# A change to a kernel

A Trainium2 kernel in raw Bass. Each change is traced through the code before it is run; then its result is given, and at the end why.

## The inputs

From the reference program:

~~~python
kernel_name = 'mk_gnn_preln_d2_gnn_r8_1e8d78'
~~~

The reference program's inputs, by name, type and shape:

~~~text
x: float32 [3750, 256]
src: int32 [120000]
dst: int32 [120000]
edge_type_8: int32 [120000]
L0_gnn_conv_weights: float32 [8, 4, 256, 64]
L0_gnn_attn_l: float32 [8, 4, 64]
L0_gnn_attn_r: float32 [8, 4, 64]
L0_gnn_h_bias: float32 [256]
L1_gnn_basis: float32 [4, 256, 256]
L1_gnn_comp: float32 [8, 4]
L1_gnn_loop_w: float32 [256, 256]
L1_gnn_h_bias: float32 [256]
L1_gnn_ln_gamma: float32 [256]
L1_gnn_ln_beta: float32 [256]
~~~

## The kernel

This version passes the check below. Parts that the changes do not touch are left out, as marked.

~~~python
from contextlib import ExitStack
import concourse.bass as bass
import numpy as np
from concourse import mybir
N, E, D, NREL, NH, HD = 3750, 120000, 256, 8, 4, 64
NB = 30
TAIL = N - (NB - 1) * 128
PAIRS = (E + NB * 255) // 256
CH = 2 * PAIRS
G = 32
KT = -(-CH // 128)
PAD = KT * 128 - CH
GROUPS = [(PAD, G - PAD)] + [(k, G) for k in range(G, KT * 128, G)]
ER, EC = 125, 960
PARTS = (slice(0, 112), slice(112, ER))
EP = E + 128
ROW0 = D + NH
FAR = 1048576.0
NEG = -1e30
CUT = 1e31
BIG = float(2.0**100)
F32, I32, BF16, FR = mybir.dt.float32, mybir.dt.int32, mybir.dt.bfloat16, mybir.dt.float32r
UPPER = -4096
ND = 5
CUTS = 15
TURN = 22
ALU = mybir.AluOpType
ACT = mybir.ActivationFunctionType
AX = mybir.AxisListType.X
VE, SE = mybir.EngineType.DVE, mybir.EngineType.Activation
def program(nc, x, src, dst, et, w0, al, ar, hb0, basis, comp, loopw, hb1, gam, bet, out):
    tab0 = nc.dram_tensor("tab0", [NB * 128 * NREL, ROW0], F32).ap()
    tab1 = nc.dram_tensor("tab1", [NB * 128 * NREL, D], F32).ap()
    w1d = [nc.dram_tensor(f"w1d{i}", [128, 2, 2304], F32).ap() for i in range(2)]
    sdst = nc.dram_tensor("sdst", [EP, 1], F32).ap()
    skey = nc.dram_tensor("skey", [EP, 1], F32).ap()
    okey = nc.dram_tensor("okey", [E], F32).ap()
    place = nc.dram_tensor("place", [N, 1], F32).ap()
    dlt = nc.dram_tensor("dlt", [KT * 128, 128], BF16).ap()
    typ = nc.dram_tensor("typ", [KT * 128, 128], BF16).ap()
    qd = nc.dram_tensor("qd", [KT * 128, 127], F32).ap()
    maskd = nc.dram_tensor("maskd", [6, KT, 4, 4, G], F32).ap()
    rtot = nc.dram_tensor("rtot", [ER], F32).ap()
    ctx = ExitStack()
    with ctx:
        def sb(name, shape, dt=F32):
            return ctx.enter_context(nc.sbuf_tensor(name, shape, dt))
        def sem(name):
            return ctx.enter_context(nc.semaphore(name))
        def over(name, shape, dt, at):
            return nc.alloc_sbuf_tensor_at(name, shape, dt, offset=at)[tuple(slice(None) for _ in shape)]
        X = sb("X", [128, NB, D])
        acc_at = nc.sbuf_base
        ACC = sb("ACC", [128, NB * ROW0])
        z_at = nc.sbuf_base
        Z = sb("Z", [128, 2 * G * ROW0])
        FE = Z[:, :].rearrange("p (s k f) -> p s k f", s=2, f=ROW0)
        ST = [Z[:, a:a + 2 * NREL * ROW0].rearrange("p (s r f) -> p s r f", s=2, f=ROW0) for a in (0, G * ROW0)]
        z0 = 2 * NREL * ROW0
        W0 = Z[:, z0:z0 + 4096].rearrange("p (c n) -> p c n", c=2)
        BAS = Z[:, z0 + 4096:z0 + 6144].rearrange("p (c b o) -> p c b o", c=2, b=4)
        PRD = Z[:, z0 + 6144:z0 + 8192]
        oh_at = nc.sbuf_base
        OHZ = sb("OHZ", [128, 2 * G * 128])
        OH = OHZ[:, :].rearrange("p (s k d) -> p s k d", s=2, d=128)
        ERB = ACC[:, 6656:6656 + NB * 32]
        DLB = OHZ[:, G * 128:].bitcast(BF16).rearrange("p (s k e) -> p s k e", s=2, e=128)
        ALR = (OHZ[:, 4800:6848], Z[:, z0 + 4096:z0 + 6144])
        DN, SN, TN, KN, JN = (OHZ[0:ER, EC * i:EC * (i + 1)] for i in range(5))
        TK = OHZ[:, 4800:5824].rearrange("p (t e) -> p t e", e=128)
        TL = OHZ[:, 5824:6848].rearrange("p (t e) -> p t e", e=128)
        H = OHZ[:, 6848:7360].rearrange("p (s f) -> p s f", s=2)
        H1 = OHZ[:, 6144:6912].rearrange("p (s f) -> p s f", s=3)
        MR = OHZ[0:48, 7360:7872].rearrange("p (g h k) -> p g h k", g=4, h=4)
# ... lines 75 to 77 left out
        DL = sb("DL", [128, KT * 128], BF16)
        KI = sb("KI", [128, KT * 128], I32)
        TD = sb("TD", [128, KT, 128])
        TY = TD[:, :, :].rearrange("p t e -> p (t e)").bitcast(BF16).rearrange("p (s c) -> p s c", s=2)
        iob = sb("iob", [128, 128])
        IDX = sb("IDX", [128, 130])
        before, ident, after = IDX[:, 0:128], IDX[:, 1:129], IDX[:, 2:130]
# ... lines 85 to 90 left out
        WH = (over("wh0", [128, 2, 2048], FR, acc_at), over("wh1", [128, 2, 2048], FR, z_at + 4 * 4160))
        WX = (over("wx0", [128, 2, 2048], FR, z_at + 4 * z0 + 32768), over("wx1", [128, 2, 2048], FR, z_at))
        WL = (over("wlh", [128, 2, 256], FR, oh_at + 4 * 4608), over("wlx", [128, 2, 256], FR, oh_at + 4 * 5120))
        HX = (over("hx0", [128, 2, 2, 256], FR, acc_at + 16384), over("hx1", [128, 2, 2, 256], FR, z_at + 4 * 12480))
        HXA = over("hxa", [128, 2, ND, 256], FR, dl_at)
        ELB = sb("ELB", [128, ND, 32])
        HM = [t[:, a:a + 512].rearrange("p (s f) -> p s f", s=2) for t, a in ((ACC, 5120), (OHZ, 5632))]
        MT = ACC[:, 5632:7680]
# ... lines 99 to 127 left out
        ERM = sb("ERM", [128, 1024])
        TLB = ERM[:, 0:512].bitcast(BF16).rearrange("p (t e) -> p t e", e=128)
        TYB = ERM[:, 512:1024].bitcast(BF16).rearrange("p (t e) -> p t e", e=128)
        LW = [ERM[:, 512 * i:512 * i + 512].rearrange("p (c o) -> p c o", c=2) for i in range(2)]
        ERG = sb("ERG", [128, G // 2, 96], BF16)
        TI = OHZ[:, 1920:2944].bitcast(I32).rearrange("p (t e) -> p t e", e=128)
# ... lines 134 to 137 left out
        EV = sb("EV", [128, G * 4])
        E2 = sb("E2", [128, G * 4])
        QQ = sb("QQ", [128, 129])
        FW = sb("FW", [128, 128])
        BW = sb("BW", [128, 128])
        MX = sb("MX", [128, 128])
        ZR = sb("ZR", [128, 128])
        EX = sb("EX", [128, 128])
        PK = sb("PK", [128, 2])
        RV = sb("RV", [1, 2, 128])
        MK = sb("MK", [1, 6, 128])
        MA = sb("MA", [128, 6, KT])
        MB = sb("MB", [128, 4, KT])
        MC = sb("MC", [128, 2, KT])
        sf = sb("sf", [1, 128])
        tb = sb("tb", [1, 128])
        CF = sb("CF", [1, 2, 128])
        CC = sb("CC", [128, 2])
# ... lines 156 to 167 left out
        PB = [ctx.enter_context(nc.psum_tensor(f"PB{i}", [128, 512], F32)) for i in range(8)]
# ... lines 169 to 171 left out
        def sort_if_needed(e):
# ... lines 173 to 175 left out
            def hold(s, to):
                e.wait_ge(s, to)
                e.sem_inc(q_1, 1)
            def chain(s, base):
                done = [0]
                def link(ins):
                    ins.then_inc(s, 1)
                    done[0] += 1
                    hold(s, base + done[0])
                return link, done
            def total(link, to):
                w = 64
                while w:
                    link(e.tensor_tensor(tree[:, 0:w], tree[:, 0:w], tree[:, w:2 * w], ALU.add))
                    w //= 2
                link(e.tensor_copy(to, tree[:, 0:1]))
# ... lines 192 to 224 left out
            with e.If(e.value_load(flag[0:1, 0:1], min_val=0, max_val=E) > 0):
# ... lines 226 to 245 left out
                e.wait_ge(q_0, 48)
                e.dma_start(eq[:, 0:ER], rtot.rearrange("(o q) -> o q", o=1).to_broadcast([ER, ER])).then_inc(q_0, 16)
                e.wait_ge(q_0, 64)
                link(e.memset(tree, 0.0))
# ... lines 250 to 263 left out
        s_m, s_w1p, s_er, s_dp, s_nx, s_mt, s_mr = (sem(f"s_{n}") for n in ("m", "w1p", "er", "dp", "nx", "mt", "mr"))
        s_tu, s_sc, s_ty, s_es, s_oh, s_pick, s_eg = (sem(f"s_{n}") for n in ("tu", "sc", "ty", "es", "oh", "pick", "eg"))
        s_e2, s_et, s_pk, s_row, s_rv, s_cf, s_cc = (sem(f"s_{n}") for n in ("e2", "et", "pk", "row", "rv", "cf", "cc"))
        s_z, s_fx, s_mx, s_zr, s_xr, s_wt, s_fm1, s_ff, s_ef = (
            sem(f"s_{n}") for n in ("z", "fx", "mx", "zr", "xr", "wt", "fm1", "ff", "ef"))
        s_sr, s_pair, s_add, s_acc, s_o1, s_ge, s_id, s_ap, s_pl = (
            sem(f"s_{n}") for n in ("sr", "pair", "add", "acc", "o1", "ge", "id", "ap", "pl"))
        s_nmean, s_sq, s_gm, s_first = (sem(f"s_{n}") for n in ("nmean", "sq", "gm", "first"))
# ... lines 272 to 292 left out
        NG = len(GROUPS)
        full = (NB - 1) * 128
        XS = ((0, 2), (2, 6), (6, 14), (14, 22), (22, NB - 1))
        NORMS = [(0, 2), (2, 6)] + [(a, a + 3) for a in range(6, NB, 3)]
        NPAIR = CH // 2
        FIN = 11
        def x_of(k):
            return next((i for i, (a, b) in enumerate(XS) if k < b), len(XS))
        def norm_of(b):
            return next(i for i, (a, c) in enumerate(NORMS) if b < c) + 1
        def hx_of(layer, b, i):
            return HXA[:, i, b, :] if layer == 0 and b < ND else HX[layer][:, i, b % 2, :]
        def product_no(layer, b, j):
            if layer == 0 and b < ND:
                return 4 * b + j + 1 if j < 4 else 4 * ND + b + 1
            return 5 * (NB * layer + b) + j + 1
        def h_of(layer, b):
            return H[:, b % 2, :] if layer == 0 else H1[:, b % 3, :]
        def reuses_hx(layer, b):
            return b > 1 and (layer == 1 or b >= ND + 2)
        def pair_no(g, q):
            return (GROUPS[g][0] - PAD) // 2 + q
        def quarters(g):
            return -(-GROUPS[g][1] // 8)
        def batch_no(g, c):
            return sum(quarters(i) for i in range(g)) + c // 8
        def halves(g):
            return 2 if GROUPS[g][1] > 4 else 1
        def scored(g, half):
            return sum(halves(i) for i in range(g)) + half + 1
        def all_scored(g):
            return scored(g, halves(g) - 1)
        def mask_loads(g):
            return 1 if GROUPS[g][1] == G else 4
        def added_in_turn(g):
            return 0 if GROUPS[g][1] <= 8 else 3 if GROUPS[g][1] <= 16 else 4
        def landed(layer, g, k):
            if layer == 0:
                return d_fe[g % 2][0], sum(16 * GROUPS[i][1] for i in range(g % 2, g + 1, 2))
            before = sum(16 * GROUPS[i][1] for i in range(g % 2, NG, 2)) if k == 0 else 0
            return d_fe[g % 2][k], before + sum(16 * max(0, min(8, GROUPS[i][1] - 8 * k)) for i in range(g % 2, g + 1, 2))
        def alone(b):
            return b % 5 in (0, 2)
        def so_far(b, kind):
            return sum(alone(k) == kind for k in range(b + 1))
        class Order:
            def __init__(self, own):
                self.own, self.count, self.past = own, {}, []
            def of(self, s=None):
                s = s or self.own
                self.count[s.num] = n = self.count.get(s.num, 0) + 1
                self.past = [(s, n), *self.past[:1]]
                return s, 1
            def last(self, k=1):
                return self.past[k - 1]
        def head_rows(n):
            return (lambda t: t.rearrange("p (h k) -> p h k", h=4),
                    lambda t: t.rearrange("p (h k) -> p h k", h=4)[:, :, 0],
                    lambda t: t.rearrange("p (h k) -> p h k", h=4)[:, :, n - 1])
        cgv, g0, m0, fz, fe, fm = (g4[:, i, :] for i in range(6))
        rings = (6, 7, 1, 0), (6, 7, 1, 2, 3, 4)
        def bank(p):
            return PB[rings[0][p % 4] if p < NPAIR else rings[1][(p - NPAIR) % 6]]
        def by_chunk(t):
            return t.rearrange("(t p) -> p t", p=128)
# ... lines 358 to 360 left out
        def _(sp):
            def load_x(i):
                a, b = XS[i]
                sp.dma_start(X[:, a:b, :], x[a * 128:b * 128, :].rearrange("(b p) f -> p b f", p=128)).then_inc(d_x[i], 16)
# ... lines 365 to 369 left out
            for a, t in enumerate((al, ar)):
                sp.dma_start(ALR[a], t.rearrange("(o r) h d -> o (r h d)", o=1).to_broadcast([128, 2048])).then_inc(d_a[a], 16)
            def load_behind(b):
                if b == 0:
# ... lines 374 to 395 left out
            for layer in range(2):
                to = (tab0, tab1)[layer].rearrange("(b p r) f -> b p r f", p=128, r=NREL)
                for b in range(NB):
                    i = NB * layer + b
                    if layer == 0 and b == ND - 1:
                        sp.wait_ge(s_fr, 8)
                        for c in range(2):
                            sp.dma_start(BAS[:, c, :, :], basis.rearrange("b (c p) o -> c p b o", p=128)[c]).then_inc(d_b[c], 16)
                    if layer == 0 and b == ND:
                        sp.wait_ge(s_tl, ND)
                        for k in range(ND):
                            sp.dma_start(to[k][:, :, D:ROW0], ELB[:, k, :].rearrange("p (r h) -> p r h", h=4)).then_inc(d_el, 16)
                    sp.wait_ge(s_ev, 3 * i + 3)
                    sp.wait_ge(s_e0, i + 1)
                    late = layer == 0 and b < ND
                    if not late:
                        sp.wait_ge(s_tl, i + 1)
                    width = D if layer == 1 or late else ROW0
                    sp.dma_start(to[b][:, :, 0:width], ST[layer][:, b % 2, :, 0:width]).then_inc(d_tab[b % 2], 16)
                    if layer == 0:
                        load_behind(b)
                    if layer == 0 and b == ND + 1:
                        sp.wait_ge(s_key, 1)
                        for p in PARTS:
# ... lines 420 to 422 left out
                        for p in PARTS:
                            sp.dma_start(sdst[0:E, 0].rearrange("(p c) -> p c", c=EC)[p, :], JN[p, :]).then_inc(d_key[2], 16)
                    if layer == 0 and b == ND + 2:
                        sp.wait_ge(s_pad, 2)
                        sp.dma_start(skey[E:EP, 0].rearrange("(p c) -> p c", p=1), SN[0:1, 0:128]).then_inc(d_key[3], 16)
                        sp.dma_start(sdst[E:EP, 0].rearrange("(p c) -> p c", p=1), SN[0:1, 128:256]).then_inc(d_key[4], 16)
                    if layer == 0 and b == TURN:
                        sp.wait_ge(s_loc, 2)
                        sp.dma_start(dlt.rearrange("(t p) e -> p t e", p=128), TLB[:, :, :]).then_inc(d_dlt, 16)
# ... lines 432 to 439 left out
                def load_targets(g):
                    k0, n = GROUPS[g]
                    sp.dma_start(DLB[:, g % 2, 0:n, :].rearrange("p k e -> p (k e)"),
                                 dlt[k0:k0 + n, :].rearrange("(o k) e -> o (k e)", o=1).to_broadcast([128, n * 128])
                                 ).then_inc(d_dlb[g % 2], 16)
                def load_types(g):
                    k0, n = GROUPS[g]
                    a = -(-n // 8)
                    sp.dma_start(TY[0:32 * a, g % 2, 0:128 * n // a],
                                 typ[k0:k0 + n, :].rearrange("(a k) e -> a (k e)", a=a).unsqueeze(1).to_broadcast([a, 32, 128 * n // a])
                                 ).then_inc(d_ty[g % 2], 16)
                def load_masks(g):
                    k0, n = GROUPS[g]
                    w = 4 // mask_loads(g)
                    for h in range(0, 4, w):
                        sp.dma_start(MK[:, :, n * h:n * h + n * w],
                                     maskd[:, k0 // 128, k0 % 128 // G, h:h + w, k0 % G:k0 % G + n].rearrange("(o i) h k -> o i (h k)", o=1)).then_inc(d_gm, 16)
                def load_steps(g):
                    k0, n = GROUPS[g]
                    sp.dma_start(QQ[0:4 * n, 1:128],
                                 qd[k0:k0 + n, :].unsqueeze(0).to_broadcast([4, n, 127])).then_inc(d_gq, 16)
                sp.wait_ge(d_dlt, 16)
                sp.wait_ge(s_er, 1)
# ... lines 463 to 484 left out
                sp.wait_ge(d_lws, 32)
                sp.wait_ge(s_pair, pair_no(NG - 2, G // 4))
                sp.dma_start(WX[1].bitcast(F32), w1d[1][:, :, 0:2048]).then_inc(d_wj[1], 16)
                sp.wait_ge(s_pair, pair_no(NG - 1, 0))
                sp.dma_start(WH[1].bitcast(F32), w1d[0][:, :, 0:2048]).then_inc(d_wj[0], 16)
                for i in range(2):
# ... lines 491 to 502 left out
        def _(pool):
# ... lines 504 to 527 left out
            for j in range(4):
                pool.wait_ge(d_w[j], 16)
            pool.dma_start(cmp_[:, :], comp.rearrange("(o r) b -> o (r b)", o=1).to_broadcast([128, 32])).then_inc(d_m[4], 16)
            for i, t in enumerate((hb0, hb1, gam, bet)):
                pool.dma_start(rows[:, i, :], t.rearrange("(o n) -> o n", o=1).to_broadcast([128, D])).then_inc(d_m[i], 16)
            pool.wait_ge(s_zero, 2)
            pool.dma_start(nxi[0:ER - 1, :], dst[EC:E].rearrange("(p c) -> p c", c=EC)[:, 0:1]).then_inc(d_e[2], 16)
# ... lines 535 to 549 left out
            def relation_weights(c, relations):
                for r in relations:
                    w = (PRD, W0[:, 0, :])[c][:, 256 * r:256 * r + 256]
                    pool.tensor_scalar(w, BAS[:, c, 0, :], cmp_[:, 4 * r:4 * r + 1], None, ALU.mult).then_inc(*o.of())
                    for b in range(1, 4):
                        pool.wait_ge(*o.last())
                        pool.tensor_scalar(MT[:, 512:768], BAS[:, c, b, :], cmp_[:, 4 * r + b:4 * r + b + 1],
                                           None, ALU.mult).then_inc(*o.of())
                        pool.wait_ge(*o.last())
                        pool.tensor_tensor(w, w, MT[:, 512:768], ALU.add).then_inc(
                            *o.of(s_w1p if r == NREL - 1 and b == 3 else None))
# ... lines 561 to 573 left out
            def fetch(layer, g, tab, width):
                k0, n = GROUPS[g]
                for k in range(n):
                    if k % 8 == 0 and g >= 2:
                        pool.wait_ge(s_pair, NPAIR * layer + min(pair_no(g - 2, k // 2 + 4), pair_no(g - 1, 0)))
                    at = bass.IndirectOffsetOnAxis(ap=KI[:, k0 + k:k0 + k + 1], axis=0)
                    pool.indirect_dma_start(FE[:, g % 2, k, 0:width], None, tab, at).then_inc(d_fe[g % 2][k // 8 * layer], 16)
# ... lines 581 to 600 left out
        def _(dv):
# ... lines 602 to 613 left out
            dv.wait_ge(*o.last())
            dv.tensor_scalar(pick[:, :], key16[:, :], own[:, 0:1], None, ALU.is_equal).then_inc(*o.of(s_pick))
            def norm_scale(a, b, no):
                dv.wait_ge(*o.last())
                dv.tensor_scalar(ve[:, a:b], mv[:, a:b, 1], 1e-5, None, ALU.add).then_inc(*o.of(s_ve))
                dv.wait_ge(s_sd, no)
                dv.reciprocal(rs[:, a:b], sd[:, a:b]).then_inc(*o.of())
                dv.wait_ge(*o.last())
                dv.scalar_tensor_tensor(nmr[:, a:b], mv[:, a:b, 0], -1.0, rs[:, a:b], ALU.mult,
                                        ALU.mult).then_inc(*o.of(s_nm))
            def first_stats(k):
                dv.wait_ge(d_x[x_of(k)], 16)
                dv.wait_ge(*o.last(2))
                dv.bn_stats(st6[:, k, :], X[:, k, :]).then_inc(*o.of())
                dv.wait_ge(*o.last())
                dv.bn_aggr(mv[:, k, :], st6[:, k, :]).then_inc(*o.of())
            def first_norm(i):
                a, b = NORMS[i]
                for k in range(a, b):
                    first_stats(k)
                norm_scale(a, b, i + 1)
            def split(raw, rest, tmp):
                dv.wait_ge(*o.last())
                dv.tensor_scalar(tmp.bitcast(I32), raw.bitcast(I32), UPPER, None, ALU.bitwise_and).then_inc(*o.of(s_wm))
                dv.wait_ge(*o.last())
                dv.tensor_tensor(rest, raw, tmp, ALU.subtract).then_inc(*o.of(s_wx))
            def flat(t):
                return t.rearrange("p c n -> p (c n)")
# ... lines 642 to 654 left out
            def fold(i):
                a, c, u = i // 4, i // 2 % 2, i % 2
                n, w = slice(1024 * u, 1024 * u + 1024), 32 * a + 16 * u
                dv.wait_ge(s_fm, i + 1)
                dv.wait_ge(*o.last(2))
                dv.tensor_reduce(wel[:, c, w:w + 16], PRD[:, n].rearrange("p (n d) -> p n d", d=HD), AX,
                                 ALU.add).then_inc(*o.of(s_fr))
            def first_columns(layer, b):
                s, i = b % 2, NB * layer + b
                dv.wait_ge(s_mm, product_no(layer, b, 0))
                if b > 1:
                    dv.wait_ge(d_tab[s], 16 * (NB // 2 * layer + b // 2))
                dv.wait_ge(*o.last(2))
                dv.tensor_copy(ST[layer][:, s, 0:2, 0:D], PB[0][:, :].rearrange("p (r f) -> p r f", r=2)).then_inc(*o.of(s_e0))
            def split_weights(c, half):
                raw = (PRD, W0[:, 0, :])[c][:, 1024 * half:1024 * half + 1024]
                up = (W0[:, 1, :], BAS[:, :, :, :].rearrange("p c b o -> p (c b o)"))[c][:, 1024 * half:1024 * half + 1024]
                dv.wait_ge(s_w1p, c + 1)
                dv.tensor_scalar(up.bitcast(I32), raw.bitcast(I32), UPPER, None, ALU.bitwise_and).then_inc(*o.of())
                dv.wait_ge(*o.last())
                dv.tensor_tensor(raw, raw, up, ALU.subtract).then_inc(*o.of(s_ws if half else None))
            def split_loop():
                raw, up = (t.rearrange("p c o -> p (c o)") for t in LW)
                dv.wait_ge(d_lw, 16)
                dv.wait_ge(*o.last(2))
                dv.tensor_scalar(up.bitcast(I32), raw.bitcast(I32), UPPER, None, ALU.bitwise_and).then_inc(*o.of())
                dv.wait_ge(*o.last())
                dv.tensor_tensor(raw, raw, up, ALU.subtract).then_inc(*o.of(s_lw))
            def edge_counts():
# ... lines 684 to 707 left out
                dv.wait_ge(*o.last(2))
                dv.tensor_scalar(SN[0:1, 0:128], iob[0:1, :], 233.0, None, ALU.mult).then_inc(*o.of(s_pad))
                dv.wait_ge(*o.last(2))
                dv.memset(SN[0:1, 128:256], FAR).then_inc(*o.of(s_pad))
# ... lines 712 to 750 left out
                def over_chunks(t):
                    return t[:, :].unsqueeze(1).to_broadcast([128, KT, NB])
# ... lines 753 to 757 left out
                dv.tensor_tensor(t830[:, :, :], over_chunks(io30), bk[:, :].unsqueeze(2).to_broadcast([128, KT, NB]),
                                 ALU.is_equal).then_inc(*o.of())
                dv.wait_ge(*o.last())
                dv.tensor_tensor(t830[:, :, :], t830[:, :, :], over_chunks(bse), ALU.mult).then_inc(*o.of())
# ... lines 762 to 769 left out
                dv.wait_ge(*o.last())
                dv.tensor_scalar(off[:, :], off[:, :], float(E), None, ALU.min).then_inc(*o.of())
                dv.wait_ge(*o.last())
                dv.tensor_copy(offi[:, :], off[:, :]).then_inc(*o.of(s_off))
                dv.wait_ge(*o.last())
                dv.tensor_scalar(lo[:, :], bk[:, :], 128.0, None, ALU.mult).then_inc(*o.of())
                dv.wait_ge(*o.last())
                dv.tensor_scalar(bkc[:, :], bk[:, :], float(NB - 1), None, ALU.min).then_inc(*o.of(s_bkc))
                yield
                dv.wait_ge(s_bt, 1)
# ... lines 780 to 805 left out
            def masks():
# ... lines 807 to 819 left out
                dv.wait_ge(*o.last())
                dv.tensor_tensor(co, df, dp, ALU.is_equal).then_inc(*o.of(s_m))
                dv.wait_ge(*o.last())
                dv.tensor_tensor(dl, df, dl, ALU.is_equal).then_inc(*o.of())
                dv.wait_ge(*o.last())
                dv.tensor_tensor(gr, co, dl, ALU.mult).then_inc(*o.of())
# ... lines 826 to 841 left out
                dv.tensor_copy(MR, PB[5][0:48, 384:512].rearrange("p (g k) -> p g k", g=4).unsqueeze(2)
                               .to_broadcast([48, 4, 4, G])).then_inc(*o.of(s_mr))
            def last_columns(layer, b):
                s, i = b % 2, NB * layer + b
                dv.wait_ge(s_mm, product_no(layer, b, 4))
                dv.wait_ge(*o.last(2))
                if layer == 0:
                    p = PB[4 + (b < ND and b % 2)]
                    to = ELB[:, b, :] if b < ND else ST[0][:, s, :, D:ROW0]
                    el = p[:, 0:32] if b < ND else p[:, 0:32].rearrange("p (r h) -> p r h", h=4)
# ... lines 852 to 858 left out
            def weights(j):
                n = slice(512 * j, 512 * j + 512)
                dv.wait_ge(d_w[j], 16)
                for c in range(2):
                    i = 2 * j + c
                    if j > 1:
                        dv.wait_ge(s_wh, i - 3)
                    split(W0[:, c, n], WX[0][:, c, n], MT[:, 512 * (i % 4):512 * (i % 4) + 512])
# ... lines 867 to 874 left out
            for b in range(NB):
# ... lines 876 to 886 left out
                if b >= ND:
                    last_columns(0, b)
                elif b == ND - 1:
                    for k in range(ND):
                        last_columns(0, k)
                if b == 3:
                    first_norm(2)
                elif b > 3 and b + 5 < NB:
                    first_stats(b + 5)
                if b > 3 and b % 3 == 0 and b + 3 < NB:
                    norm_scale(b + 3, b + 6, 3 + (b - 3) // 3)
                if b >= ND - 1:
# ... lines 899 to 918 left out
            def load_places(g):
                k0, n = GROUPS[g]
                at = nc.values_load_multi_w_load_instructions(
                    b260[k0 // 128:k0 // 128 + 1, k0 % 128 // 2:(k0 % 128 + n) // 2], engines=[VE],
                    min_val=0, max_val=(NB - 1) * ROW0, skip_runtime_bounds_check_because=
                    "the number of the block is clamped to NB - 1 on the chip")[1]
                for i, v in enumerate(at):
                    places[pair_no(g, i)] = v
            def add(i, width, done):
                a = ACC[:, bass.ds(places[i], width)]
                previous = o.last()
                dv.wait_ge(s_pair, done + i + 1)
                dv.tensor_tensor(a, a, bank(done + i)[:, 0:width], ALU.add).wait_op(*previous, "sem-ge").then_inc(*o.of(s_add))
            def types(g):
                n = GROUPS[g][1]
                rows_, w = 32 * -(-n // 8), 64 * min(n, 8)
                dv.wait_ge(d_ty[g % 2], 16 * (g // 2 + 1))
                for i in range(0, 128 * min(n, 8), 512):
                    dv.wait_ge(s_sc, scored(g, i // 512))
                    dv.scalar_tensor_tensor(ERM[0:rows_, i:i + min(512, 2 * w - i)], TY[0:rows_, g % 2, i:i + min(512, 2 * w - i)], own[0:rows_, 1:2],
                                            PB[2 + i // 512][0:rows_, 0:min(512, 2 * w - i)], ALU.is_equal, ALU.mult).then_inc(*o.of(s_ty))
            def onehot0(g, c):
                k0, n = GROUPS[g]
                w = min(8, n - c)
                if g:
                    dv.wait_ge(s_pair, min(pair_no(g - 1, c // 2 + 4), pair_no(g, 0)))
                dv.tensor_tensor(OH[:, 0, c:c + w, :], DL[:, k0 + c:k0 + c + w].unsqueeze(2).to_broadcast([128, w, 128]),
                                 lanes.unsqueeze(1).to_broadcast([128, w, 128]), ALU.is_equal).then_inc(*o.of(s_oh))
            def scale_rows(g, c):
                s, n = g % 2, GROUPS[g][1]
                w = min(8, n - c)
                f = FE[:, s, c:c + w, 0:D].rearrange("p k (h d) -> p k h d", h=4)
                weights = PB[5][:, 256:256 + 4 * n].rearrange("p (h k) -> p k h", h=4)[:, c:c + w, :]
                dv.wait_ge(*o.last(2))
                dv.tensor_tensor(f, f, weights.unsqueeze(3).to_broadcast([128, w, 4, HD]),
                                 ALU.mult).then_inc(*o.of(s_sr))
            def attend(g):
                k0, n = GROUPS[g]
                R, s = 4 * n, g % 2
                hk, first, final = head_rows(n)
                et_, etr = PB[4][0:R, 0:128], PB[4][0:R, 127::-1]
                qf, qb = QQ[0:R, 0:128], QQ[0:R, 128:0:-1]
                ga, gb, mf, mb, co, gr = (MK[:, i, 0:R] for i in range(6))
# ... lines 962 to 987 left out
                L, B = RV[:, 0, 0:R], RV[:, 1, 0:R]
# ... lines 989 to 1035 left out
            def rescale(g):
                at = places[pair_no(g, 0)]
                a = ACC[:, bass.ds(at, D)].rearrange("p (h d) -> p h d", h=4)
                den = ACC[:, bass.ds(dv.snap(at + D, min_val=D, max_val=(NB - 1) * ROW0 + D), 4)]
                dv.wait_ge(*o.last())
                dv.tensor_tensor(a, a, F4[:, :].unsqueeze(2).to_broadcast([128, 4, HD]), ALU.mult).then_inc(*o.of())
                dv.wait_ge(*o.last(2))
                dv.tensor_tensor(den, den, F4[:, :], ALU.mult).then_inc(*o.of())
            lanes, shift, gamma = PB[5][:, 384:512], PB[0][:, 0:256], PB[5][:, 0:256]
            dv.wait_ge(*o.last())
            dv.tensor_copy(lanes, iob[:, :]).then_inc(*o.of())
            dv.wait_ge(*o.last())
            types(0)
            load_places(0)
            onehot0(0, 0)
            for g in range(NG):
                k0, n = GROUPS[g]
                q0 = pair_no(g, 0)
                begun, before = (added_in_turn(g - 1), GROUPS[g - 1][1] // 2) if g else (0, 0)
                steps = attend(g)
                next(steps)
                next(steps)
                for q in range(begun, min(5, before)):
                    add(q0 - before + q, ROW0, 0)
                next(steps)
                for q in range(5, min(8, before)):
                    add(q0 - before + q, ROW0, 0)
                next(steps)
                for q in range(8, min(11, before)):
                    add(q0 - before + q, ROW0, 0)
                next(steps, None)
                scale_rows(g, 0)
                for q in range(11, before):
                    add(q0 - before + q, ROW0, 0)
                if g:
                    rescale(g)
                for c in range(8, n, 8):
                    scale_rows(g, c)
                    if c == 8:
                        for q in range(3):
                            add(q0 + q, ROW0, 0)
                    if c == 16:
                        add(q0 + 3, ROW0, 0)
                if g + 1 < NG:
                    types(g + 1)
                for c in range(8, n, 8):
                    onehot0(g, c)
                if g + 1 < NG:
                    onehot0(g + 1, 0)
                    load_places(g + 1)
            for q in range(added_in_turn(NG - 1), GROUPS[NG - 1][1] // 2):
                add(pair_no(NG - 1, q), ROW0, 0)
            def finish(b):
                s = b % 2
                a = ACC[:, ROW0 * b:ROW0 * b + D].rearrange("p (h d) -> p h d", h=4)
                dv.wait_ge(*o.last())
                dv.tensor_scalar(dn4[:, s, :], ACC[:, ROW0 * b + D:ROW0 * (b + 1)], 1e-30, None, ALU.max).then_inc(*o.of())
                dv.wait_ge(*o.last())
                dv.reciprocal(rc4[:, s, :], dn4[:, s, :]).then_inc(*o.of())
                dv.wait_ge(*o.last())
                dv.tensor_tensor(H0[:, s, :].rearrange("p (h d) -> p h d", h=4), a,
                                 rc4[:, s, :].unsqueeze(2).to_broadcast([128, 4, HD]), ALU.mult).then_inc(*o.of())
                dv.wait_ge(*o.last())
                dv.tensor_tensor(H0[:, s, :], H0[:, s, :], rows[:, 0, :], ALU.add).then_inc(*o.of())
# ... lines 1100 to 1119 left out
            def onehot(g):
                k0, n = GROUPS[g]
                if g >= 2:
                    dv.wait_ge(s_pair, NPAIR + pair_no(g - 1, 0))
                dv.tensor_tensor(OH[:, g % 2, 0:n, :], DL[:, k0:k0 + n].unsqueeze(2).to_broadcast([128, n, 128]),
                                 lanes.unsqueeze(1).to_broadcast([128, n, 128]), ALU.is_equal).then_inc(*o.of(s_o1))
            dv.wait_ge(s_mm, 10 * NB)
            dv.wait_ge(s_hi, 2 * NB)
# ... lines 1128 to 1132 left out
            onehot(1)
            for g in range(NG):
                k0, n = GROUPS[g]
                load_places(g)
# ... lines 1137 to 1140 left out
                for q in range(n // 2):
                    add(pair_no(g, q), D, NPAIR)
                if g + 2 < NG:
                    onehot(g + 2)
            def stats(first):
                for b in range(first, first + 10):
                    dv.wait_ge(s_ge, b + 1)
                    dv.wait_ge(*o.last(2))
                    dv.bn_stats(st6[:, b, :], ACC[:, ROW0 * b:ROW0 * b + D]).then_inc(*o.of())
                    dv.wait_ge(*o.last())
                    dv.bn_aggr(mv[:, b, :], st6[:, b, :]).then_inc(*o.of())
# ... lines 1152 to 1177 left out
        def _(ac):
            o = Order(o_act)
            def root(a, b, no):
                ac.wait_ge(s_ve, no)
                ac.activation(sd[:, a:b], ve[:, a:b], ACT.Sqrt).then_inc(*o.of(s_sd))
            def relu(layer, b):
                s, i = b % 2, NB * layer + b
                ac.wait_ge(s_nm, norm_of(b) if layer == 0 else FIN + b)
                if layer == 0 and b > 1:
                    ac.wait_ge(s_tr, i - 1)
                if layer == 1 and b > 2:
                    ac.wait_ge(s_tl, i - 2)
                ac.activation(h_of(layer, b), X[:, b, :], ACT.Relu, bias=nmr[:, b:b + 1],
                              scale=rs[:, b:b + 1]).then_inc(*o.of(s_h))
            def upper(layer, b):
                s, i = b % 2, NB * layer + b
                ac.wait_ge(s_hm, i + 1)
                if reuses_hx(layer, b):
                    ac.wait_ge(s_mm, product_no(layer, b - 2, 4))
                ac.activation(hx_of(layer, b, 0), HM[layer][:, s, :], ACT.Copy).then_inc(*o.of(s_hi))
            def columns(layer, b, j):
                s, i = b % 2, NB * layer + b
                ac.wait_ge(s_mm, product_no(layer, b, j))
                if b > 1:
                    ac.wait_ge(d_tab[s], 16 * (NB // 2 * layer + b // 2))
                ac.activation(ST[layer][:, s, 2 * j:2 * j + 2, 0:D], PB[j][:, :].rearrange("p (r f) -> p r f", r=2),
                              ACT.Copy).then_inc(*o.of(s_ev))
            root(0, 2, 1)
            for layer in range(2):
# ... lines 1207 to 1239 left out
                def turned(g):
                    d = DLB[:, g % 2, 0:GROUPS[g][1], :].rearrange("p k e -> p (k e)")
                    ac.wait_ge(d_dlb[g % 2], 16 * (g // 2 + 1))
                    ac.activation(d, d, ACT.Abs, bias=kid[:, 0:1], scale=-1.0).then_inc(*o.of())
                    ac.wait_ge(*o.last())
                    ac.activation(d, d, ACT.Relu, bias=ones[:, 0:1], scale=-1.0).then_inc(*o.of(s_tu))
                def stage(g):
                    k0, n = GROUPS[g]
                    at = nc.values_load_multi_w_load_instructions(
                        b32[k0 // 128:k0 // 128 + 1, k0 % 128 // 2:(k0 % 128 + n) // 2], engines=[SE],
                        min_val=0, max_val=(NB - 1) * 32, skip_runtime_bounds_check_because=
                        "the number of the block is clamped to NB - 1 on the chip")[1]
                    if g:
                        ac.wait_ge(s_sc, all_scored(g - 1))
                    for q in range(n // 2):
                        ac.activation(ERG[:, q, :].rearrange("p (i r) -> p i r", i=3), ER3[:, :, bass.ds(at[q], 32)],
                                      ACT.Copy).then_inc(*o.of(s_eg if q == n // 2 - 1 else None))
# ... lines 1257 to 1260 left out
                for g in range(NG):
                    k0, n = GROUPS[g]
                    R = 4 * n
# ... lines 1264 to 1277 left out
            def scaled(first):
                ac.wait_ge(s_nm, FIN + NB + first // 10)
                for b in range(first, first + 10):
                    a = ACC[:, ROW0 * b:ROW0 * b + D]
                    if not alone(b):
                        ac.activation(a, a, ACT.Identity, bias=nmr[:, b:b + 1], scale=rs[:, b:b + 1]).then_inc(*o.of(s_id))
# ... lines 1284 to 1296 left out
        def _(pe):
            def flip(layer, b):
                s, i = b % 2, NB * layer + b
                pe.wait_ge(s_h, i + 1)
                if b > 1:
                    pe.wait_ge(s_lo, i - 1)
                pe.transpose(PB[6 + s][:, 0:128], h_of(layer, b)[:, 0:128], ident[:, :])
                pe.transpose(PB[6 + s][:, 128:256], h_of(layer, b)[:, 128:256], ident[:, :]).then_inc(s_tr, 1)
            def product(layer, b, to, parts):
                for i in range(2):
                    hx = hx_of(layer, b, i)
                    for c in range(2):
                        for u in range(2 - i):
                            last = pe.matmul(to, hx[:, 128 * c:128 * c + 128], parts[u](c),
                                             start=(i == 0 and c == 0 and u == 0), stop=(i == 1 and c == 1))
                last.then_inc(s_mm, 1)
            def columns(layer, b, j):
                i = NB * layer + b
                if b == 0 and layer == 0:
                    pe.wait_ge(s_wh, 2 * j + 2)
                    pe.wait_ge(s_wx, 2 * j + 2)
                if b == 0 and layer == 1 and j == 0:
                    pe.wait_ge(d_wj[0], 16)
                    pe.wait_ge(d_wj[1], 16)
                if j == 0:
                    pe.wait_ge(s_hi, i + 1)
                    pe.wait_ge(s_lo, i + 1)
                if b and j == 0:
                    pe.wait_ge(s_e0, i)
                elif b:
                    pe.wait_ge(s_ev, 3 * (i - 1) + j)
                product(layer, b, PB[j][:, :], [lambda c, w=w: w[:, c, 512 * j:512 * j + 512] for w in (WH[layer], WX[layer])])
            def rest(layer, b):
                i, n = NB * layer + b, 64 if layer == 0 else 256
                if b == 0 and layer == 0:
                    pe.wait_ge(s_wh, 9)
                    pe.wait_ge(s_wx, 9)
                elif b == 0:
                    pe.wait_ge(d_wj[2], 16)
                    pe.wait_ge(d_wj[3], 16)
                else:
                    pe.wait_ge(s_tl, i - (layer == 0 and b < ND))
                product(layer, b, PB[4 + (layer == 0 and b < ND and b % 2)][:, 0:n], [lambda c, w=w: w[:, c, :] for w in ((weh, wex) if layer == 0 else WL)])
            pair = 0
            def weigh(g, q, width, slot):
                nonlocal pair
                if 4 <= pair < NPAIR:
                    pe.wait_ge(s_add, pair - 3)
                if pair >= NPAIR + 6:
                    pe.wait_ge(s_add, pair - 5)
                p = bank(pair)[:, 0:width]
                pe.matmul(p, OH[:, slot, 2 * q, :], FE[:, g % 2, 2 * q, 0:width], start=True, stop=False)
                pe.matmul(p, OH[:, slot, 2 * q + 1, :], FE[:, g % 2, 2 * q + 1, 0:width],
                          start=False, stop=True).then_inc(s_pair, 1)
                pair += 1
            pe.wait_ge(s_const, 1)
            flip(0, 0)
            for b in range(NB):
# ... lines 1355 to 1360 left out
                if b >= ND:
                    rest(0, b)
                elif b == ND - 1:
                    for k in range(ND):
                        rest(0, k)
# ... lines 1366 to 1381 left out
            def scores(g, half):
                k0, n = GROUPS[g]
                if half == 0:
                    pe.wait_ge(s_eg, g + 1)
                    if g == 0:
                        pe.wait_ge(s_ev, 3 * NB)
                        pe.wait_ge(s_tl, NB)
                for m in (2 * half, 2 * half + 1):
                    for a in range(-(-n // 8)):
                        q = 4 * a + m
                        if q >= n // 2:
                            continue
                        for i in range(3):
                            last = pe.matmul(PB[2 + half][32 * a:32 * a + 32, 256 * (m % 2):256 * (m % 2) + 256],
                                             ERG[:, q, 32 * i:32 * i + 32],
                                             DLB[:, g % 2, 2 * q:2 * q + 2, :].rearrange("p k e -> p (k e)"),
                                             start=(i == 0), stop=(i == 2))
                last.then_inc(s_sc, 1)
            def select(g):
                n = GROUPS[g][1]
                parts = -(-n // 8)
                pe.wait_ge(s_ty, all_scored(g))
                if g == 0:
                    pe.wait_ge(s_pick, 1)
                for j in range(min(n, 8)):
                    to = PB[4][:, 128:256].rearrange("p (a k h) -> p a k h", a=4, h=4)[:, 0:parts, j, :]
                    last = pe.matmul(to, ERM[0:32 * parts, 128 * j:128 * j + 128],
                                     pick[0:32 * parts, 0:4 * parts].rearrange("p (a h) -> p a h", h=4), start=True, stop=True)
                last.then_inc(s_es, 1)
            def late(g, a, b):
                for q in range(a, min(b, GROUPS[g][1] // 2)) if g >= 0 else ():
                    if q % 4 == 0:
                        pe.wait_ge(s_oh if q else s_sr, batch_no(g, 2 * q) + 1)
                    weigh(g, q, ROW0, 0)
            pe.wait_ge(s_minus, 1)
            pe.wait_ge(s_const, 2)
            pe.wait_ge(s_m, 1)
            dl, co, no, none = MB[:, 1, :], MA[:, 4, :], MK[0:1, 0, 0:KT], MK[0:1, 1, 0:KT]
            pe.matmul(PB[5][:, 256:256 + KT], before, dl, start=True, stop=False)
            pe.matmul(PB[5][:, 257:256 + KT], MX[:, :], dl[:, 0:KT - 1], start=False, stop=False)
            pe.matmul(PB[5][:, 256:256 + KT], ident[0:1, :], no, start=False, stop=True).then_inc(s_dp, 1)
            pe.wait_ge(s_m, 3)
            pe.matmul(PB[5][:, 264:264 + KT], after, co, start=True, stop=False)
            pe.matmul(PB[5][:, 264:263 + KT], ZR[:, :], co[:, 1:KT], start=False, stop=False)
            pe.matmul(PB[5][:, 264:264 + KT], ident[0:1, :], none, start=False, stop=True).then_inc(s_nx, 1)
            pe.wait_ge(s_m, 4)
            pe.transpose(PB[5][0:48, 384:512], MA[:, :, :].rearrange("p i t -> p (i t)"), ident[:, :]).then_inc(s_mt, 1)
            for half in range(halves(0)):
                scores(0, half)
            select(0)
            pe.wait_ge(s_acc, 1)
            for g in range(NG):
                k0, n = GROUPS[g]
                R = 4 * n
                pe.wait_ge(s_e2, g + 1)
                pe.transpose(PB[4][0:R, 0:128], E2[:, 0:R], ident[:, :]).then_inc(s_et, 1)
                late(g - 1, 4, 5)
                pe.wait_ge(s_pk, g + 1)
                pe.transpose(PB[5][0:1, 0:R], PK[0:R, 0:1], ident[0:R, 0:R])
                pe.transpose(PB[5][0:1, 128:128 + R], PK[0:R, 1:2], ident[0:R, 0:R]).then_inc(s_row, 1)
                late(g - 1, 5, 8)
                pe.wait_ge(s_cf, g + 1)
                pe.matmul(PB[4][0:R, 256:257], CF[:, 0, 0:R], ones[0:1, 0:1], start=True, stop=True)
                pe.matmul(PB[4][0:R, 257:258], CF[:, 1, 0:R], ones[0:1, 0:1], start=True, stop=True).then_inc(s_cc, 1)
                late(g - 1, 8, 11)
                pe.wait_ge(s_xr, g + 1)
                pe.transpose(PB[5][:, 256:256 + R], EX[0:R, :], ident[0:R, 0:R]).then_inc(s_wt, 1)
                if g:
                    pe.wait_ge(s_fm1, g)
                    pe.matmul(PB[4][:, 400:404], OH[0:1, 0, 0, :], fm, start=True, stop=True).then_inc(s_ff, 1)
                late(g - 1, 11, 16)
                if g + 1 < NG:
                    scores(g + 1, 0)
                late(g, 0, 3)
                if g + 1 < NG and halves(g + 1) > 1:
                    scores(g + 1, 1)
                late(g, 3, 4)
                if g + 1 < NG:
                    select(g + 1)
            late(NG - 1, 4, 16)
            pe.wait_ge(s_nm, FIN)
            flip(1, 0)
            for b in range(NB):
                columns(1, b, 0)
                columns(1, b, 1)
                if b + 1 < NB:
# ... lines 1468 to 1470 left out
                rest(1, b)
            for g in range(NG):
                n = GROUPS[g][1]
                pe.wait_ge(s_o1, g + 1)
# ... lines 1475 to 1478 left out
_INS = ['x', 'src', 'dst', 'edge_type_8', 'L0_gnn_conv_weights', 'L0_gnn_attn_l', 'L0_gnn_attn_r', 'L0_gnn_h_bias',
        'L1_gnn_basis', 'L1_gnn_comp', 'L1_gnn_loop_w', 'L1_gnn_h_bias', 'L1_gnn_ln_gamma', 'L1_gnn_ln_beta']
def kernel(**inputs):
# ... lines 1482 to 1485 left out
    for name in _INS:
# ... lines 1487 to 1491 left out
        args.append(nc.dram_tensor(f"in_{name}", a.shape, mybir.dt.from_np(a.dtype), kind="ExternalInput").ap())
    o = nc.dram_tensor("out_0", (N, D), F32, kind="ExternalOutput").ap()
# ... lines 1494 to 1497 left out
~~~

## The check

Each version is built for the chip and then run in the instruction-level simulator with its race detector on. The run must end, and the outputs must be finite and agree with the reference within bounds. A version can fail by a data race, a semaphore race, a deadlock, NaN or inf, wrong values, a read of memory that it has not written, or a refusal by the build. The simulator fills memory that was never written with NaN and refuses most reads of bytes that still belong to an earlier tile.

## Change 1, to the kernel above

~~~diff
--- before.py
+++ after.py
@@ -325,7 +325,9 @@
         def mask_loads(g):
             return 1 if GROUPS[g][1] == G else 4
         def added_in_turn(g):
-            return 0 if GROUPS[g][1] <= 8 else 3 if GROUPS[g][1] <= 16 else 4
+            return 0 if GROUPS[g][1] <= 8 else 9 if g == NG - 1 else 4
+        def cuts(g):
+            return (6, 10, 14) if g == NG - 1 else (5, 8, 11)
         def landed(layer, g, k):
             if layer == 0:
                 return d_fe[g % 2][0], sum(16 * GROUPS[i][1] for i in range(g % 2, g + 1, 2))
@@ -1055,30 +1057,35 @@
                 steps = attend(g)
                 next(steps)
                 next(steps)
-                for q in range(begun, min(5, before)):
+                cut = cuts(g)
+                for q in range(begun, min(cut[0], before)):
                     add(q0 - before + q, ROW0, 0)
                 next(steps)
-                for q in range(5, min(8, before)):
+                for q in range(cut[0], min(cut[1], before)):
                     add(q0 - before + q, ROW0, 0)
+                if g == NG - 1:
+                    onehot0(g, 8)
                 next(steps)
-                for q in range(8, min(11, before)):
+                for q in range(cut[1], min(cut[2], before)):
                     add(q0 - before + q, ROW0, 0)
+                if g == NG - 1:
+                    onehot0(g, 16)
                 next(steps, None)
                 scale_rows(g, 0)
-                for q in range(11, before):
+                for q in range(cut[2], before):
                     add(q0 - before + q, ROW0, 0)
                 if g:
                     rescale(g)
                 for c in range(8, n, 8):
                     scale_rows(g, c)
-                    if c == 8:
-                        for q in range(3):
+                    if c == 8 or g == NG - 1:
+                        for q in range(3 * (c // 8 - 1), 3 * (c // 8)):
                             add(q0 + q, ROW0, 0)
-                    if c == 16:
+                    elif c == 16:
                         add(q0 + 3, ROW0, 0)
                 if g + 1 < NG:
                     types(g + 1)
-                for c in range(8, n, 8):
+                for c in range(8 if g + 1 < NG else 24, n, 8):
                     onehot0(g, c)
                 if g + 1 < NG:
                     onehot0(g + 1, 0)
@@ -1412,6 +1419,8 @@
                 for q in range(a, min(b, GROUPS[g][1] // 2)) if g >= 0 else ():
                     if q % 4 == 0:
                         pe.wait_ge(s_oh if q else s_sr, batch_no(g, 2 * q) + 1)
+                        if q and g == NG - 1:
+                            pe.wait_ge(s_sr, batch_no(g, 2 * q) + 1)
                     weigh(g, q, ROW0, 0)
             pe.wait_ge(s_minus, 1)
             pe.wait_ge(s_const, 2)
@@ -1435,21 +1444,21 @@
                 R = 4 * n
                 pe.wait_ge(s_e2, g + 1)
                 pe.transpose(PB[4][0:R, 0:128], E2[:, 0:R], ident[:, :]).then_inc(s_et, 1)
-                late(g - 1, 4, 5)
+                late(g - 1, 4, cuts(g)[0])
                 pe.wait_ge(s_pk, g + 1)
                 pe.transpose(PB[5][0:1, 0:R], PK[0:R, 0:1], ident[0:R, 0:R])
                 pe.transpose(PB[5][0:1, 128:128 + R], PK[0:R, 1:2], ident[0:R, 0:R]).then_inc(s_row, 1)
-                late(g - 1, 5, 8)
+                late(g - 1, *cuts(g)[0:2])
                 pe.wait_ge(s_cf, g + 1)
                 pe.matmul(PB[4][0:R, 256:257], CF[:, 0, 0:R], ones[0:1, 0:1], start=True, stop=True)
                 pe.matmul(PB[4][0:R, 257:258], CF[:, 1, 0:R], ones[0:1, 0:1], start=True, stop=True).then_inc(s_cc, 1)
-                late(g - 1, 8, 11)
+                late(g - 1, *cuts(g)[1:3])
                 pe.wait_ge(s_xr, g + 1)
                 pe.transpose(PB[5][:, 256:256 + R], EX[0:R, :], ident[0:R, 0:R]).then_inc(s_wt, 1)
                 if g:
                     pe.wait_ge(s_fm1, g)
                     pe.matmul(PB[4][:, 400:404], OH[0:1, 0, 0, :], fm, start=True, stop=True).then_inc(s_ff, 1)
-                late(g - 1, 11, 16)
+                late(g - 1, cuts(g)[2], 16)
                 if g + 1 < NG:
                     scores(g + 1, 0)
                 late(g, 0, 3)
~~~

### Trace

1. The diff, in order.
- `added_in_turn`: the last group gives 9; other groups of more than 8 chunks give 4.
- `cuts(g)`: (6, 10, 14) for the last group, else (5, 8, 11).
- DVE loop: windows follow `cut`. For the last group `onehot0(g, 8)` comes before the fourth `next`, and `onehot0(g, 16)` before `next(steps, None)`. Touched: OH slot 0, DL, `lanes` in PB[5], `s_oh`, `s_pair`.
- DVE tail: three adds behind each `scale_rows` of the last group; only `onehot0(g, 24)` stays at the end.
- PE `late`: an added `s_sr` wait for the last group.
- PE loop: `late(g - 1, ...)` bounds follow `cuts(g)`.

2. Numbers. PAIRS = 127650 // 256 = 498, CH = 996, KT = 8, PAD = 28. GROUPS is (28, 4), then (32, 32) to (992, 32), so NG = 32 and the last g is 31. `pair_no(30, 0)` = 466, `pair_no(31, 0)` = 482, NPAIR = 498. No group has 5 to 16 chunks, so dropping the value 3 changes nothing. Group 0 has n = 4 and gives 0.

3. Does `s_oh` still count batches in order? `batch_no(31, 0) + 1` = 1 + 4*30 + 1 = 122, from `onehot0(31, 0)` at the end of g = 30. Batches 8, 16 and 24 give 123, 124 and 125, in that order. The counts hold. For g = 1 the cycle is 2, then 3, 4, 5, as before.

4. OH reuse. `onehot0(31, 8)` waits `s_pair` >= `pair_no(30, 8)` = 474, so pairs 4 to 7 of group 30, the readers of chunks 8 to 15, are done. `onehot0(31, 16)` waits 478, `onehot0(31, 24)` waits 482. The `s_ff` matmul reads chunk 0 only. No write meets a reader in SBUF.

5. Windows at g = 31, for deadlock. DVE adds q = 4, 5, then 6 to 9, then 10 to 13, then 14, 15. PE issues `late(30, 4, 6)`, `(6, 10)`, `(10, 14)`, `(14, 16)` at the matching points. `weigh` waits `s_add` >= pair - 3. Pair q = 5 is 471 and needs 468, while 470 were added in turn. q = 9 (475) needs 472, met by the add of q = 5 in the earlier window. q = 13 (479) needs 476, met by the add of q = 9. q = 15 (481) needs 478, met by q = 11. No cycle shows here. A middle group, g = 10, keeps 5, 8, 11 and its old counts. At g = 0, `late(-1, ...)` iterates over `()`.

6. The tail of g = 31. Pairs 0 to 2 need `s_sr` 122 and `s_add` up to 481, given by adds of group 30 through q = 14. q = 3 needs 482, all of group 30. q = 4 waits `s_oh` 123 and `s_sr` 123. DVE does `scale_rows` 8 and adds 0 to 2, `scale_rows` 16 and adds 3 to 5, `scale_rows` 24 and adds 6 to 8. Pair 8 needs `s_oh` 124, already given, `s_sr` 124, given by `scale_rows(31, 16)`, and `s_add` 487, given by add q = 4. q = 12 needs `s_oh` 125, and `onehot0(31, 24)` follows add 8 without needing pair 12. The final loop starts at 9 and ends at 15, so no pair is added twice or lost.

7. Could PE read FE before it is scaled, since `s_oh` now precedes `scale_rows`? The new line `pe.wait_ge(s_sr, batch_no(g, 2 * q) + 1)` closes it: 123, 124, 125 are exactly the scalings at c = 8, 16, 24.

8. `o.last()` after an inserted one-hot names `s_oh`. The next add or attend step waits on a later instruction of the strict FIFO DVE queue. The first add after the old `onehot0` run took the same dependence, so the chain's counts stay consistent; `Order.count` is keyed by semaphore. The values 123 to 125 remain monotone.

9. PSUM banks. `onehot0` reads `lanes` = `PB[5][:, 384:512]` on all partitions. Previously every such read at c >= 8 stood after `next(steps, None)`, when PE's next PB[5] write waited for a later `s_pk`. At the new places, what does PE do in PB[5]? It transposes rows into `PB[5][0:1, ...]` before `s_row`, and transposes EX into `PB[5][:, 256:256 + R]` after `s_xr`.

10. First new place, c = 8. The add of q = 9 has waited `s_pair` >= 476. Those pairs follow the row transposes on PE, and matmuls complete in program order, so those writes are over. The next PB[5] write needs `s_xr`, behind `s_cf`, `s_cc` and `late(30, 10, 14)`. If this window directly follows `s_cf`, the CC values are still unconsumed and EX cannot exist yet. That place appears ordered.

11. Second new place, c = 16. It waits only `s_pair` >= 478, after add q = 13 saw 480. On PE, pair 13 is directly followed by `pe.wait_ge(s_xr, g + 1)` and `pe.transpose(PB[5][:, 256:256 + R], EX[0:R, :], ...)`. PE needs only adds through q = 9 to finish pair 13, so it does not wait for this window. The transpose may run while DVE does adds 10 to 13 and then reads `lanes`.

12. Could `s_xr` depend on a DVE step after this window? The lines of attend and the ACT loop that decide it are left out. The printed structure gives a hint: adds in each window use pairs issued before PE's next wait, and `late(g - 1, 8, 11)` stands just before the `s_xr` wait. That fits a window filling DVE's time while ACT does the exponential and PE the transpose. ACT is the engine with Exp. Then nothing orders the read with the write; DVE's wait on `s_wt` comes later, in the final step.

13. Do disjoint columns save it? The Trainium skill's PSUM page says two engines on one bank and quadrant at once collide even at different addresses, reads included, and asks for guarding by bank. Columns 256 to 383 written and 384 to 511 read are both bank 5, all four quadrants for R = 128.

14. Weighing. Counts, adds, OH reuse and scaling order close. The open access is the `lanes` read of `onehot0(31, 16)` against the EX transpose in PB[5]. It depends on an unseen yield position, so it is likely rather than certain. The forecast is a race through a PSUM bank conflict.

Verdict before the run: it fails with a data race (chance of passing: 40 in 100).

### Result

The version failed with a data race.

~~~text
PsumBankConflict: PSUM bank conflict (core 0): DVE READ(PB5) and the earlier PE WRITE(PB5) both use PSUM bank 5, partitions 0-31, and nothing orders them: the earlier instruction is PE instruction #3913 and engine DVE is only synchronized with PE instructions through #3912.
Prior Instruction I-30813 :  PE Matmult wait:S[s_xr]>=32 out=[dt.float32@PB5_set+256:[[512, 128], [1, 128]]] in=[dt.float32@IDX_set+1:[[130, 128], [1, 128]], dt.float32@EX_set:[[128, 128], [1, 128]]] start_tensor_calc=True stop_tensor_calc=True is_transpose=True tile_size=(128, 128) tile_position=(0, 0)  update:S[s_wt]++1
Current Instruction I-15376 : DVE TensorTensor wait:S[s_pair]>=478 out=[dt.float32@OHZ_set+2048:[[8192, 128], [1, 1024]]] in=[dt.bfloat16@DL_set+1008:[[1024, 128], [1, 8], [0, 128]], dt.float32@PB5_set+384:[[512, 128], [0, 8], [1, 128]]] op=AluOpType.is_equal  update:S[s_oh]++1
~~~

## Trying a fix

Step 11 found this fault: the read is `onehot0(g, 16)`, waiting `s_pair` 478; the write is the EX transpose, PE #3913, behind `s_xr` 32, with DVE synchronized only through #3912. The batch can follow `next(steps, None)`, behind which `scale_rows(g, 0)` already safely reads that transpose's result.

~~~diff
--- before.py
+++ after.py
@@ -1069,8 +1069,8 @@
                 for q in range(cut[1], min(cut[2], before)):
                     add(q0 - before + q, ROW0, 0)
+                next(steps, None)
+                scale_rows(g, 0)
                 if g == NG - 1:
                     onehot0(g, 16)
-                next(steps, None)
-                scale_rows(g, 0)
                 for q in range(cut[2], before):
                     add(q0 - before + q, ROW0, 0)
~~~

The moved read of `lanes` follows a DVE read that is already ordered after the transpose, so the transpose is ordered before it too. Batch order still gives `s_oh` 123, 124, 125, and pair 8 needs 124 only later, so no cycle appears. `onehot0(g, 8)` stays: the later EX write executed without a report against it. The chain from add through scaling and one-hot to add existed before. A fault hidden in the new tail is the remaining risk. Chance of passing: 87 in 100.

The patched version passed the check.

The pass confirms that the c = 16 batch is ordered after the `EX` transpose when it follows `scale_rows(g, 0)`; the patched version was not run on a chip. The wait inside attend that supplies this order is left out, so its form is inferred. The patch cures the fault. It gives up that batch's place beside attend's last step; `onehot0(g, 8)` and `onehot0(g, 24)` stay, and no other printed place needs mending.

## Why change 1 failed

The rule is the Trainium skill's PSUM page: two engines on one bank and quadrant at the same time collide even at different columns, reads included. Before the change, the one-hots at c >= 8 stood after `next(steps, None)` and `scale_rows`, which reads the transposed weights; the change put the last group's c = 16 batch in front of both. The wait on `s_wt` is likely in attend's left-out lines. If the accesses overlap on a chip, it raises `PSUM_COLLISION` and the read can return wrong data. That is a real harm; not run.

The trace in hindsight. The forecast was right. Steps 9, 11 and 13 decided it, and they hold. Step 12 guessed from the window layout, since attend is left out; the message settles that the read and the write are unordered. Step 10's clearance of the c = 8 read also leaned on an "If" about attend. The patched version leaves that read in its new place and passed, which bears the clearance out. The counts 474, 478 and 482 for OH reuse, 122 to 125 for the batches and 487 for pair 490 recount correctly.

To carry over. When an instruction is moved among another engine's steps, list every PSUM bank it reads or writes, constants kept there included, and check that each access by another engine to that bank and quadrant, a read as well as a write, is ordered with it. Waits that protect its output buffer need not cover its inputs.
